# A change to a kernel

A Trainium2 kernel in raw Bass. Each change is traced through the code before it is run; then its result is given, and at the end why.

## The inputs

The reference program's inputs, by name, type and shape:

~~~text
L0_attn_x: float32 [4, 1024, 1024]
L0_attn_wq_w: float32 [1024, 1024]
L0_attn_wq_b: float32 [1024]
L0_attn_wk_w: float32 [1024, 256]
L0_attn_wk_b: float32 [256]
L0_attn_wv_w: float32 [1024, 256]
L0_attn_wv_b: float32 [256]
L0_attn_wo_w: float32 [1024, 1024]
L0_attn_wo_b: float32 [1024]
L0_ffn_router_w: float32 [4, 1024]
L0_ffn_A: float32 [4, 16, 1024]
L0_ffn_B: float32 [4, 1024, 16]
L0_c: float32 [4, 1024]
L0_wmod: float32 [1024, 6144]
~~~

## The kernel

This version passes the check below. Parts that the changes do not touch are left out, as marked.

~~~python
from contextlib import ExitStack
import concourse.bass as bass
from concourse import mybir
ALU = mybir.AluOpType
ACT = mybir.ActivationFunctionType
F32 = mybir.dt.float32
F32R = mybir.dt.float32r
BF16 = mybir.dt.bfloat16
AX_X = mybir.AxisListType.X
P = 128
EPS = 1e-5
GATE_FLOOR = 0.25
def is_int(i, value):
    return isinstance(i, int) and i == value
def adaln_block(nc, x, w_q, w_k, w_v, w_o, b_q, b_k, b_v, b_o, lora_in, lora_out, c_t, w_mod, ident_in, earlier_in, out):
    NTOK, D = x.shape
    NB = c_t.shape[2]
    S = NTOK // NB
    KT = D // P
    NKV = w_k.shape[1]
    HD = 32
    REP = D // NKV
    G = NKV // HD
    E = 4
    R = lora_out.shape[0] // E
    BLK = 512
# ... lines 27 to 29 left out
    NIT = NB * G
    q_hi_d = nc.dram_tensor("q_hi_d", (NIT, P, S), F32, kind="Internal").ap()
# ... lines 32 to 36 left out
    mod_raw_d = nc.dram_tensor("mod_raw_d", (4, NB, D), F32, kind="Internal").ap()
    mod_gate_d = nc.dram_tensor("mod_gate_d", (4, NB, D), F32, kind="Internal").ap()
    with ExitStack() as whole:
        def keep(name, shape, dt):
            return whole.enter_context(nc.sbuf_tensor(name, shape, dt))
        ident = keep("ident", [P, P], F32)
# ... lines 43 to 48 left out
def project(nc, x, w_q, w_k, w_v, b_q, b_k, b_v, c_t, w_mod, ident_in, ident,
            q_hi_d, q_lo_d, k_hi_d, k_lo_d, v_d, mod_raw_d, mod_gate_d):
    NTOK, D = x.shape
    NB = c_t.shape[2]
    KT = D // P
    NKV = w_k.shape[1]
    KVT = NKV // P
    HD = 32
    G = NKV // HD
    NW = D + 2 * NKV
    BLK = 512
    HALF = 256
# ... lines 61 to 67 left out
    OBANKS = 4
# ... lines 69 to 101 left out
    with ExitStack() as ctx:
        def sb(name, shape, dt):
            return ctx.enter_context(nc.sbuf_tensor(name, shape, dt))
        def sem(name):
            return ctx.enter_context(nc.semaphore(name))
# ... lines 107 to 128 left out
        eps = sb("eps", [P, 1], F32)
# ... lines 130 to 132 left out
        t_ps = ctx.enter_context(nc.psum_tensor("t_ps", [P, 2, 512], F32))
        o_ps = ctx.enter_context(nc.psum_tensor("o_ps", [P, OBANKS, 512], F32))
        m_ps = ctx.enter_context(nc.psum_tensor("m_ps", [P, 512], F32))
# ... lines 136 to 150 left out
        waited = sem("waited")
        ln_step = sem("ln_step")
# ... lines 153 to 156 left out
        o_ready = sem("o_ready")
        o_taken = sem("o_taken")
# ... lines 159 to 169 left out
        with nc.Block() as block:
            @block.sync
            def _(sp):
                def fetch(half):
                    if not is_int(half, 0):
                        sp.wait_ge(turned, half * KT)
                    sp.dma_start(xn[:, :, :], x[bass.ds(half * HALF, HALF), :].rearrange("(t p) d -> p t d", p=P))\
                      .then_inc(x_in, 16)
                sp.dma_start(cs[:, :, :], c_t).then_inc(small_in, 16)
                sp.dma_start(ident[:, :], ident_in).then_inc(small_in, 16)
                sp.dma_start(bias_qk[:, 0:QG], b_q).then_inc(small_in, 16)
                sp.dma_start(bias_qk[:, QG:QK], b_k).then_inc(small_in, 16)
                sp.dma_start(bias_v[:, :], b_v.partition_broadcast(P)).then_inc(small_in, 16)
                for ch in range(MOD_CHUNKS):
# ... lines 184 to 189 left out
                    sp.dma_start(stage[:, ch % SLOTS, :], w_mod_t[:, ch // 2, (ch % 2) * D:(ch % 2 + 1) * D])\
# ... lines 191 to 207 left out
                def do(i, b, par, evs, vec):
                    cols = slice(par * BLK, (par + 1) * BLK)
                    for ev in evs:
                        if ev == ("fetch", 0) and is_int(i, 0):
# ... lines 212 to 214 left out
                        elif ev[0] == "group" and ev[1] < QK:
# ... lines 216 to 224 left out
                            sp.dma_start(dst_hi[rows, cols], o_hi[:, g % 2, :].bitcast(F32)).then_inc(qk_out[g % 2], 16)
                            sp.wait_ge(o_lo_done, i * QK + (g + 1))
                            sp.dma_start(dst_lo[rows, cols], o_lo[:, g % 2, :].bitcast(F32)).then_inc(qk_out[g % 2], 16)
                        elif ev[0] == "group":
                            v = ev[1] - QK
                            sp.wait_ge(o_taken, i * NG + (ev[1] + 1))
# ... lines 231 to 233 left out
                        elif ev[0] == "rows":
                            if ev == ("rows", 0) and is_int(vec, 0):
                                sp.wait_ge(wkv_lo_done, KT)
                            sp.wait_ge(stage_used, vec * (2 * SLOTS) + (MOD_CHUNKS + ev[1] * SLOTS))
                            for s in range(SLOTS):
                                sp.dma_start(stage[:, s, :],
                                             w_mod_t[:, ev[1] * SLOTS + s, bass.ds(vec * D + 2 * D, D)])\
                                  .then_inc(stage_in[s], 16)
                        elif ev == ("mod", 1):
                            sp.wait_ge(row_ready, vec + 1)
                            for j in range(4):
                                src = slice(32 * j, 32 * j + 25, 8)
                                for d, t in ((mod_raw_d, mrow), (mod_gate_d, mgate)):
                                    dst = d.rearrange("v b n -> (v b) n")[bass.ds(vec * NB, NB),
# ... lines 248 to 253 left out
                sp.wait_ge(row_out, 16 * 8 * NB)
            @block.scalar
            def _(act):
                act.wait_ge(small_in, 80)
                nc.scalar.activation(ce[:, :, :], cs[:, :, :], ACT.Exp, scale=-1.0).then_inc(c_exp, 1)
                def weights(ch):
                    slot, kt = ch % SLOTS, ch % KT
                    act.wait_ge(stage_in[slot], w_count(ch))
                    cols = slice(0, D) if ch < KT else slice(D, NW)
                    nc.scalar.copy(w_hi[:, kt, cols], stage[:, slot, 0:cols.stop - cols.start])\
                      .then_inc(w_hi_done, 1)
                def do(i, b, par, evs, vec):
                    for ev in evs:
                        if ev[0] == "stats":
                            half = i * 2 + (2 + ev[1])
                            act.wait_ge(stats_done, half + 1)
                            nc.scalar.activation(std[:, :], mv[:, :, 1], ACT.Sqrt, bias=eps[:, 0:1])\
# ... lines 271 to 273 left out
                        elif ev[0] == "turn":
                            hf, kt = ev[1:]
                            tile = tile_at(i, hf, kt)
                            if kt == 0 and hf == 0 and not is_int(i, -1):
                                act.wait_ge(o_ready, i * NG)
                            act.wait_ge(h_ready, tile + 1)
                            nc.scalar.copy(h_hi[:, 1 - par, kt, hf * HALF:(hf + 1) * HALF], h_f[:, bank_at(i, hf, kt), :])\
                              .then_inc(h_hi_done, 1)
                        elif ev[0] == "group" and ev[1] < QK:
                            g = ev[1]
                            act.wait_ge(o_taken, i * NG + (g + 1))
                            act.wait_ge(qk_out[g % 2], i * (32 * QK // 2) + 32 * (g // 2))
                            nc.scalar.copy(o_hi[:, g % 2, :], o_f[:, g % 2, :]).then_inc(o_hi_done, 1)
# ... lines 287 to 289 left out
            def _(pool):
                def weights(ch):
                    slot, kt = ch % SLOTS, ch % KT
                    pool.wait_ge(w_hi_done, ch + 1)
                    nc.gpsimd.tensor_tensor(w_lo[:, kt, D:NW], stage[:, slot, 0:NW - D],
                                            w_hi[:, kt, D:NW].bitcast(F32),
                                            ALU.subtract).then_inc(wkv_lo_done, 1)
                def do(i, b, par, evs, vec):
                    for ev in evs:
                        if ev[0] == "turn":
                            hf, kt = ev[1:]
                            tile = tile_at(i, hf, kt)
                            cols = slice(hf * HALF, (hf + 1) * HALF)
                            pool.wait_ge(h_hi_done, tile + 1)
                            nc.gpsimd.tensor_tensor(h_lo[:, 1 - par, kt, cols], h_f[:, bank_at(i, hf, kt), :],
                                                    h_hi[:, 1 - par, kt, cols].bitcast(F32), ALU.subtract)\
# ... lines 306 to 308 left out
                        elif ev[0] == "group" and ev[1] < QK:
                            g = ev[1]
                            pool.wait_ge(o_hi_done, i * QK + (g + 1))
                            nc.gpsimd.tensor_tensor(o_lo[:, g % 2, :], o_f[:, g % 2, :],
                                                    o_hi[:, g % 2, :].bitcast(F32), ALU.subtract)\
# ... lines 314 to 317 left out
            def _(dve):
                nc.vector.memset(eps[:, :], EPS)
                dve.wait_ge(c_exp, 1)
                nc.vector.tensor_scalar(cr[:, :, :], ce[:, :, :], 1.0, None, ALU.add).then_inc(c_step, 1)
# ... lines 322 to 324 left out
                nc.vector.tensor_tensor(cr[:, :, :], cs[:, :, :], ce[:, :, :], ALU.mult).then_inc(c_step, 1)
                dve.wait_ge(c_step, 3)
                nc.vector.tensor_copy(c_rep[:, :, :].rearrange("p k (b r) -> p k b r", b=NB),
                                      cr[:, :, :].unsqueeze(3).broadcast_to([P, KT, NB, 8])).then_inc(c_done, 1)
                def do(i, b, par, evs, vec):
                    for ev in evs:
                        if ev[0] == "stats":
                            half = i * 2 + (2 + ev[1])
                            xs = normed(i, ev[1])
                            if not is_int(i, -1):
                                dve.wait_ge(x_in, half * 16)
                            else:
                                dve.wait_ge(x1_in if ev[1] else x_in, 16)
                            for t in range(HT):
                                for c in range(2):
                                    last = nc.vector.bn_stats(stats[:, t, c, :], xs[:, t, c * 512:(c + 1) * 512])
                            last.then_inc(ln_step, 1)
                            dve.wait_ge(ln_step, half * 2 + 1)
                            dve.sem_inc(waited, 1)
                            for t in range(HT):
                                last = nc.vector.bn_aggr(mv[:, t, :], stats[:, t, :, :].rearrange("p c s -> p (c s)"))
                            last.then_inc(stats_done, 1)
                        elif ev[0] == "norm":
                            half = i * 2 + (2 + ev[1])
                            dve.wait_ge(std_done, half + 1)
                            nc.vector.reciprocal(rstd[:, :], std[:, :]).then_inc(ln_step, 1)
                            dve.wait_ge(ln_step, half * 2 + 2)
                            for t in range(HT):
                                xs = normed(i, ev[1])[:, t, :]
                                last = nc.vector.tensor_scalar(xs, xs, mv[:, t, 0:1], rstd[:, t:t + 1],
                                                               ALU.subtract, ALU.mult)
                            last.then_inc(xn_ready, 1)
                        elif ev[0] == "shift":
# ... lines 358 to 360 left out
                            m = t_ps[:, 0, :].rearrange("p (c v j b r) -> p v j c b r", c=KT // 2, v=2, j=2, b=NB)
                            nc.vector.tensor_copy(shift[:, :, :].rearrange("p (j c) b -> p j c b", j=2),
                                                  m[:, 0, :, :, :, 0])
                            nc.vector.tensor_scalar(scale1[:, :, :].rearrange("p (j c) b -> p j c b", j=2),
                                                    m[:, 1, :, :, :, 0], 1.0, None, ALU.add).then_inc(mod_step, 1)
                            dve.wait_ge(mod_step, 3)
                        elif ev[0] == "w" and ev[1] < KT:
                            ch = ev[1]
                            dve.wait_ge(w_hi_done, ch + 1)
                            nc.vector.tensor_tensor(w_lo[:, ch, 0:D], stage[:, ch % SLOTS, :],
                                                    w_hi[:, ch, 0:D].bitcast(F32), ALU.subtract)\
                              .then_inc(wq_lo_done, 1)
                        elif ev[0] == "turn":
# ... lines 374 to 377 left out
                            if not (is_int(i, -1) and kt == 0):
                                dve.wait_ge(h_lo_done, tile - 1)
                            at = b + par
                            nc.vector.tensor_scalar(h_f[:, bank, :], t_ps[:, bank, 0:HALF],
                                                    scale1[:, kt, bass.ds(at, 1)], shift[:, kt, bass.ds(at, 1)],
                                                    ALU.mult, ALU.add).then_inc(h_ready, 1)
                        elif ev[0] == "group":
                            g = ev[1]
                            dve.wait_ge(o_ready, i * NG + (g + 1))
                            bank = (par * NG + g) % OBANKS
                            if g < QK:
                                if not (is_int(i, 0) and g < 2):
                                    dve.wait_ge(o_lo_done, i * QK + (g - 1))
                                nc.vector.tensor_scalar(o_f[:, g % 2, :], o_ps[:, bank, :], bias_qk[:, g:g + 1],
                                                        None, ALU.add).then_inc(o_taken, 1)
                            else:
                                v = g - QK
                                dve.wait_ge(v_out[v % 2], i * (16 * VG // 2) + 16 * (v // 2))
                                nc.vector.tensor_tensor(v_f[:, v % 2, :], o_ps[:, bank, 0:NKV], bias_v[:, :],
                                                        ALU.add).then_inc(o_taken, 1)
                        elif ev == ("mod", 1):
# ... lines 399 to 406 left out
                            nc.vector.scalar_tensor_tensor(mmax[:, :], mrow[:, :], 0.0, mmax[:, :], ALU.is_ge, ALU.mult)
                            nc.vector.scalar_tensor_tensor(mmin[:, :], mrow[:, :], 0.0, mmin[:, :], ALU.is_lt, ALU.mult)\
                              .then_inc(row_step, 1)
                            dve.wait_ge(row_step, vec * 3 + 3)
                            nc.vector.tensor_tensor(mgate[:, :], mmax[:, :], mmin[:, :], ALU.add).then_inc(row_ready, 1)
# ... lines 412 to 414 left out
            def _(pe):
                pe.wait_ge(c_done, 1)
                for kt in range(KT):
# ... lines 418 to 420 left out
                    for j in range(4):
                        last = nc.tensor.matmul(m_ps[32 * j:32 * j + 32, :], c_rep[:, kt, :],
                                                stage[:, (2 * kt + j // 2) % SLOTS, (j % 2) * 512:(j % 2 + 1) * 512],
                                                start=kt == 0, stop=kt == KT - 1)
                    last.then_inc(stage_used, 2)
                def first_groups(kt):
                    pe.wait_ge(h_lo_done, 2 * kt + 2)
                    pe.wait_ge(wq_lo_done, kt + 1)
                    for g in range(OBANKS):
                        for n, (h, w) in enumerate(((h_hi, w_hi), (h_hi, w_lo), (h_lo, w_hi))):
                            last = nc.tensor.matmul(o_ps[:, g, :], w[:, kt, g * P:(g + 1) * P], h[:, 0, kt, :],
                                                    start=kt == 0 and n == 0, stop=kt == KT - 1 and n == 2)
                        if kt == KT - 1:
                            last.then_inc(o_ready, 1)
                def do(i, b, par, evs, vec):
                    for ev in evs:
                        if ev[0] == "turn":
                            hf, kt = ev[1:]
                            half = i * 2 + (2 + hf)
                            tile = tile_at(i, hf, kt)
                            pe.wait_ge(xn_ready, half + 1)
                            if not (is_int(i, -1) and kt == 0):
                                pe.wait_ge(h_ready, tile - 1)
                            for t in range(HT):
                                last = nc.tensor.transpose(t_ps[:, bank_at(i, hf, kt), t * P:(t + 1) * P],
                                                           normed(i, hf)[:, t, kt * P:(kt + 1) * P], ident[:, :])
                            last.then_inc(turned, 1)
                        elif ev[0] == "shift":
                            pe.wait_ge(mod_step, 1)
                            for c in range(KT // 2):
                                last = nc.tensor.transpose(t_ps[:, 0, c * P:(c + 1) * P],
                                                           o_f[:, 0, c * P:(c + 1) * P], ident[:, :])
                            last.then_inc(mod_step, 1)
# ... lines 454 to 457 left out
                        elif ev[0] == "group" and is_int(i, 0) and ev[1] < OBANKS:
                            pass
                        elif ev[0] == "group":
# ... lines 461 to 463 left out
                            if is_int(i, 0) and g == QG:
                                pe.wait_ge(wkv_lo_done, KT)
                            pe.wait_ge(o_taken, i * NG + (g - OBANKS + 1))
                            bank = (par * NG + g) % OBANKS
                            for kt in range(KT):
                                for n, (h, w) in enumerate(((h_hi, w_hi), (h_hi, w_lo), (h_lo, w_hi))):
                                    begin, end = kt == 0 and n == 0, kt == KT - 1 and n == 2
                                    if g < QK:
                                        last = nc.tensor.matmul(o_ps[:, bank, :], w[:, kt, g * P:(g + 1) * P],
                                                                h[:, par, kt, :], start=begin, stop=end)
                                    else:
                                        v = g - QK
                                        last = nc.tensor.matmul(o_ps[:, bank, 0:NKV],
                                                                h[:, par, kt, v * P:(v + 1) * P],
                                                                w[:, kt, D + NKV:NW], start=begin, stop=end)
                            last.then_inc(o_ready, 1)
                        elif ev[0] == "mod":
                            part = ev[1]
                            if part == 0 and not (is_int(vec, 0)):
                                pe.wait_ge(row_ready, vec)
                            for s in range(SLOTS):
                                pe.wait_ge(stage_in[s], vec * 32 + (stage_base[s] + 16 * (part + 1)))
                                for j in range(4):
                                    last = nc.tensor.matmul(m_ps[32 * j:32 * j + 32, 0:HALF],
# ... lines 488 to 491 left out
                                last.then_inc(stage_used, 1)
# ... lines 493 to 495 left out
def attend(nc, w_o, ident, wo_hi, wo_lo, q_hi_d, q_lo_d, k_hi_d, k_lo_d, v_d, att_d):
    NIT, _, S = q_hi_d.shape
    HD = 32
    REP = P // HD
    KT = w_o.shape[0] // P
    D = w_o.shape[1]
    SCALE = float(HD) ** -0.5
    QW = 512
# ... lines 504 to 537 left out
    assert all(ring[e][0] == "s" for step in PLAN for _, e in step[1:])
    def exists(pair, e):
        if isinstance(pair, int):
# ... lines 541 to 546 left out
    def below(i, value):
        return isinstance(i, int) and i < value
    with ExitStack() as ctx:
        def sb(name, shape, dt):
            return ctx.enter_context(nc.sbuf_tensor(name, shape, dt))
        def ps(name, shape):
            return ctx.enter_context(nc.psum_tensor(name, shape, F32))
        def sem(name):
            return ctx.enter_context(nc.semaphore(name))
# ... lines 556 to 560 left out
        ones = sb("ones", [P, HD], F32)
# ... lines 562 to 581 left out
        consts = sem("consts")
# ... lines 583 to 612 left out
        with nc.Block() as block:
            @block.sync
            def _(sp):
# ... lines 616 to 637 left out
                for part in range(2):
                    ks = slice(part * KT // 2, (part + 1) * KT // 2)
                    sp.dma_start(p_t[:, ks, 0:D // QW, :],
# ... lines 641 to 643 left out
                def do(pair, slot, it):
# ... lines 645 to 647 left out
                    if slot % 2 == 0 and not is_int(it, NIT - 1):
                        load_k(it + 1, 1 - u)
                    if below(pair, NPAIR - QR + 1) or not isinstance(pair, int):
# ... lines 651 to 653 left out
                    if slot % 2 == 1 and not is_int(it, NIT - 1):
# ... lines 655 to 662 left out
            def _(pool):
                nc.gpsimd.memset(ones[:, :], 1.0)
                nc.gpsimd.memset(m_parts[:, :, :, :], 0.0)
                nc.gpsimd.tensor_copy(ident_b[:, :], ident[:, :]).then_inc(consts, 1)
                for k in range(KT):
                    pool.wait_ge(wo_hi_done, k + 1)
                    nc.gpsimd.tensor_tensor(wo_lo[:, k, :], p_t[:, k, 0:D // QW, :].rearrange("p j n -> p (j n)"),
                                            wo_hi[:, k, :].bitcast(F32), ALU.subtract).then_inc(wo_lo_done, 1)
                def do(pair, slot, it):
                    total = p_sum[:, slot % 2, :, :]
                    for kt in range(1, SUMMED):
# ... lines 674 to 681 left out
                        nc.gpsimd.tensor_tensor(total, before, p_t[:, kt, :, :], ALU.add).then_inc(sum_done, 1)
                pairs(pool, do)
            @block.scalar
            def _(act):
                def put(pair, slot, e):
# ... lines 687 to 694 left out
                    nc.scalar.copy(q_st[STACK:ROWS, slot, jj, :], s_ps[STACK:ROWS, e % 2, :]).then_inc(m_put, 1)
                for k in range(KT):
                    act.wait_ge(wo_in[k // (KT // 2)], 16)
                    nc.scalar.copy(wo_hi[:, k, :], p_t[:, k, 0:D // QW, :].rearrange("p j n -> p (j n)"))\
                      .then_inc(wo_hi_done, 1)
                start(put)
                def take_num(pair):
# ... lines 702 to 704 left out
                    nc.scalar.copy(num_sb[:, :], num_ps[:, :]).then_inc(num_taken, 1)
# ... lines 706 to 727 left out
            def _(dve):
                nc.vector.memset(k_st[STACK:ROWS, :, :].bitcast(F32), 1.0).then_inc(consts, 1)
                dve.wait_ge(consts, 2)
                def entry(pair, slot, e):
# ... lines 732 to 745 left out
                    nc.vector.tensor_scalar(part[0], mx[:, jj, :], -1.0, None, ALU.mult).then_inc(m_step, 1)
                    dve.wait_ge(m_step, base + 1)
                    nc.vector.scalar_tensor_tensor(rest1[:, :], mx[:, jj, :], -1.0, part[0], ALU.mult,
                                                   ALU.subtract).then_inc(m_step, 1)
# ... lines 750 to 752 left out
                    nc.vector.tensor_tensor(rest2[:, :], rest1[:, :], part[1], ALU.subtract).then_inc(m_step, 1)
# ... lines 754 to 756 left out
                def divide(pair, par, piece):
# ... lines 758 to 764 left out
                    elif piece == 2:
                        dve.wait_ge(rden_step, pair * 2 + 1)
                        nc.vector.transpose(rden[:, :], rden_c[:, :].unsqueeze(2).broadcast_to([P, QW // 32, 32]))\
                          .then_inc(rden_step, 1)
                    else:
# ... lines 770 to 773 left out
                        nc.vector.tensor_tensor(a_sb[:, par, :], num_sb[:, :], rden[:, :], ALU.mult)\
# ... lines 775 to 785 left out
            def _(pe):
                pe.wait_ge(consts, 2)
                def entry(pair, slot, e):
                    if not exists(pair, e):
                        return
                    if is_int(pair, NPAIR):
# ... lines 792 to 803 left out
                    if ring[e][0] == "s":
                        jj, t = ring[e][1:]
                        for n in range(NQW):
                            last = nc.tensor.matmul(s_ps[:, e % 2, n * QW:(n + 1) * QW],
# ... lines 808 to 810 left out
                        last.then_inc(s_ready, 1)
                    else:
                        jj = ring[e][1]
                        pe.wait_ge(m_made, pair * HEADS + (jj + 1))
                        for t in range(NKT):
                            last = nc.tensor.matmul(s_ps[:, e % 2, t * P:(t + 1) * P],
                                                    m_parts[:, jj % HEADS, t, :], ident_b[:, :], start=True, stop=True)
                        last.then_inc(m_ready, 1)
# ... lines 819 to 828 left out
                def add_num(pair, slot, s):
# ... lines 830 to 835 left out
                    for c in range(REP):
                        last = nc.tensor.matmul(num_ps[c * HD:(c + 1) * HD, :], v_sb[:, slot // 2, s, :],
                                                p_t[:, s, c, :], start=s == 0, stop=s == NKT - 1)
                    last.then_inc(num_done, 1)
                def add_den(pair, s):
                    if s == SUMMED and not below(pair, 1):
                        pe.wait_ge(den_taken, pair)
                    for c in range(REP):
                        last = nc.tensor.matmul(den_ps[c * HD:(c + 1) * HD, :], ones[:, :], p_t[:, s, c, :],
                                                start=s == SUMMED, stop=False)
                    last.then_inc(den_done, 1)
                def add_sum(pair, par):
                    pe.wait_ge(sum_done, pair * SUMS + SUMS)
                    for c in range(REP):
                        last = nc.tensor.matmul(den_ps[c * HD:(c + 1) * HD, :], ones[:, :], p_sum[:, par, c, :],
                                                start=False, stop=True)
                    last.then_inc(sum_used, 1)
# ... lines 853 to 874 left out
                add_sum(NPAIR - 1, 1)
def finish(nc, x, b_o, lora_in, lora_out, earlier_in, ident, wo_hi, wo_lo, att_d, mod_raw_d, mod_gate_d, out):
    NTOK, D = x.shape
    KT = D // P
    NB = mod_raw_d.shape[1]
    G = att_d.shape[0] // NB
    E = 4
    ER = lora_out.shape[0]
    R = ER // E
    LORA_SCALE = 4.0
# ... lines 885 to 891 stand in the diff
        def ps(name, shape):
            return ctx.enter_context(nc.psum_tensor(name, shape, F32))
# ... lines 894 to 909 stand in the diff
        a_lo = sb("a_lo", [P, 2, KT, P], F32R)
        x_sb = sb("x_sb", [P, 4, D], F32)
        x1 = sb("x1", [P, XR, D], F32)
        xn = sb("xn2", [P, D], F32)
        h_t = sb("h_t", [P, 2, KT, P], F32)
        stats = sb("stats2", [P, 2, 6], F32)
        mv = sb("mv2", [P, 2], F32)
        std = sb("std2", [P, 1], F32)
        rstd = sb("rstd2", [P, 1], F32)
        mid = sb("mid", [P, ER + E], F32)
        above = sb("above", [P, E, E], F32)
        tied = sb("tied", [P, E, E], F32)
        rank = sb("rank", [P, E], F32)
        top = sb("top", [P, 1], F32)
        low = sb("low", [P, E], F32)
        ex = sb("ex", [P, E], F32)
# ... lines 926 to 933 stand in the diff
        d_ps = ps("d_ps", [P, HW])
        MID_T = slice(P, 2 * P)
        bo_in = sem("bo_in")
# ... lines 937 to 944 stand in the diff
        mod_turned = sem("mod_turned")
        a_in = [sem(f"a_in{u}") for u in range(2)]
        x_in = [sem(f"x_in{u}") for u in range(4)]
# ... lines 948 to 953 stand in the diff
        std_done = sem("std2_done")
        xn_ready = sem("xn2_ready")
        waited = sem("waited2")
        waited_pe = sem("waited_pe")
        turned = sem("turned2")
        h_ready = sem("h2_ready")
        mid_ready = sem("mid_ready")
        r_step = sem("r_step")
        low_ready = sem("low_ready")
        ex_done = sem("ex_done")
# ... lines 964 to 969 stand in the diff
        def slots(eng, do):
            for t in range(TPB):
                do(t, 0, t)
            with eng.Fori(1, NB) as b:
                for t in range(TPB):
                    do(b * TPB + t, b, t)
            for t in range(LAG):
                do(NT + t, NB, t)
        LAG = 4
        def tile_of(slot, b, t, lag):
            if isinstance(slot, int) and not 0 <= slot - lag < NT:
                return None
            return slot - lag, (b if t >= lag else b - 1), (t - lag) % TPB
        def batch(table, b):
            return table[:, bass.ds(b, 1), :].rearrange("p b n -> p (b n)")
        with nc.Block() as block:
            @block.sync
            def _(sp):
                for u in range(XR):
# ... lines 989 to 995 stand in the diff
                              .then_inc(mod_in, 16)
                        for b in range(NB):
                            sp.dma_start(ga[:, b, :], mod_gate_d[0, b, :].partition_broadcast(P)).then_inc(ga_in, 16)
# ... lines 999 to 1007 stand in the diff
                    if now:
                        T, b, t = now
                        u = t % 2
                        if not (is_int(T, 0) or is_int(T, 1)):
                            sp.wait_ge(a_lo_done, T - 1)
                        src = att_d.rearrange("i p s -> (i p) s")[bass.ds(b * (G * P), G * P), t * P:(t + 1) * P]
                        sp.dma_start(a_f[:, u, :, :], src.rearrange("(k p) s -> p k s", p=P)).then_inc(a_in[u], 16)
                        if not (isinstance(T, int) and T < 4):
                            sp.wait_ge(x1_ready, T - 3)
                        sp.dma_start(x_sb[:, t % 4, :], x[bass.ds(T * P, P), :]).then_inc(x_in[t % 4], 16)
                def both(slot, b, t):
                    do(slot, b, t)
                    if isinstance(slot, int):
                        tables(slot)
                    old = tile_of(slot, b, t, LAG)
                    if old:
                        T, _, t = old
                        sp.wait_ge(y_ready, T * 2 + 2)
                        sp.dma_start(out[bass.ds(T * P, P), :], x1[:, t % XR, :]).then_inc(y_out[t % XR], 16)
                slots(sp, both)
                for u in range(XR):
                    sp.wait_ge(y_out[u], 16 * NT // XR + 16)
            @block.gpsimd
            def _(pool):
                def do(slot, b, t):
                    now = tile_of(slot, b, t, 0)
                    if now:
                        T, b, t = now
                        u = t % 2
                        pool.wait_ge(a_hi_done, T + 1)
                        nc.gpsimd.tensor_tensor(a_lo[:, u, :, :], a_f[:, u, :, :], a_hi[:, u, :, :].bitcast(F32),
                                                ALU.subtract).then_inc(a_lo_done, 1)
                    if is_int(slot, 2):
                        pool.wait_ge(lora_loaded, LORA_LOADS)
# ... lines 1042 to 1050 stand in the diff
                def do(slot, b, t):
                    now = tile_of(slot, b, t, 0)
                    if now:
                        T, _, tt = now
                        u = tt % 2
                        act.wait_ge(a_in[u], (T - u) * 8 + 16)
                        if not (is_int(T, 0) or is_int(T, 1)):
                            act.wait_ge(o_ready, T * 2 - 2)
                        nc.scalar.copy(a_hi[:, u, :, :], a_f[:, u, :, :]).then_inc(a_hi_done, 1)
                    now = tile_of(slot, b, t, 2)
                    if now:
                        act.wait_ge(var_done, now[0] + 1)
                        nc.scalar.activation(std[:, :], mv[:, 1:2], ACT.Sqrt, bias=eps[:, 0:1]).then_inc(std_done, 1)
                    now = tile_of(slot, b, t, 3)
# ... lines 1065 to 1067 left out
                    now = tile_of(slot, b, t, 2)
                    if now:
                        T, bb, tt = now
                        act.wait_ge(mod_ready, 1)
                        act.wait_ge(turned, T + 1)
                        for kt in range(KT):
                            last = nc.scalar.activation(h_t[:, tt % 2, kt, :], t_ps[:, kt * P:(kt + 1) * P],
                                                        ACT.Identity, bias=batch(shift2, bb)[:, kt:kt + 1],
                                                        scale=batch(scale2, bb)[:, kt:kt + 1])
                        last.then_inc(h_ready, 1)
                    now = tile_of(slot, b, t, 3)
# ... lines 1079 to 1098 stand in the diff
                                        1.0, None, ALU.add).then_inc(mod_ready, 1)
                dve.wait_ge(ga_in, 16 * NB)
                def do(slot, b, t):
                    now = tile_of(slot, b, t, 2)
                    if now:
                        T, bb, tt = now
                        xs = x1[:, tt % XR, :]
# ... lines 1106 to 1112 stand in the diff
                        dve.wait_ge(x1_ready, T + 1)
                        for c in range(2):
                            last = nc.vector.bn_stats(stats[:, c, :], xs[:, c * HW:(c + 1) * HW])
                        last.then_inc(ln_step, 1)
                        dve.wait_ge(ln_step, T * 3 + 2)
                        dve.sem_inc(waited, 1)
                        nc.vector.bn_aggr(mv[:, :], stats[:, :, :].rearrange("p c s -> p (c s)")).then_inc(var_done, 1)
                        dve.wait_ge(std_done, T + 1)
                        nc.vector.reciprocal(rstd[:, :], std[:, :]).then_inc(ln_step, 1)
                        dve.wait_ge(ln_step, T * 3 + 3)
                        if not is_int(T, 0):
# ... lines 1124 to 1129 stand in the diff
                        at = [0]
                        if is_int(T, 0):
                            dve.wait_ge(lora_loaded, LORA_LOADS)
                        def step(ins):
                            at[0] += 1
                            ins.then_inc(r_step, 1)
                            dve.wait_ge(r_step, T * STEPS + at[0])
                        STEPS = 9
                        dve.wait_ge(mid_ready, T + 1)
                        step(nc.vector.tensor_copy(mid[:, :], g_ps[:, 0:ER + E]))
                        logit = mid[:, ER:ER + E]
                        rows = logit.unsqueeze(2).broadcast_to([P, E, E])
                        cols = logit.unsqueeze(1).broadcast_to([P, E, E])
                        nc.vector.tensor_tensor(above[:, :, :], cols, rows, ALU.is_gt)
                        nc.vector.tensor_tensor(tied[:, :, :], cols, rows, ALU.is_equal)
                        step(nc.vector.tensor_reduce(top[:, :], logit, AX_X, ALU.max))
                        nc.vector.tensor_scalar(low[:, :], logit, top[:, 0:1], None, ALU.subtract).then_inc(low_ready, 1)
                        step(nc.vector.tensor_tensor(tied[:, :, :], tied[:, :, :], earlier[:, :, :], ALU.mult))
                        step(nc.vector.tensor_tensor(above[:, :, :], above[:, :, :], tied[:, :, :], ALU.add))
                        step(nc.vector.tensor_reduce(rank[:, :], above[:, :, :], AX_X, ALU.add))
                    now = tile_of(slot, b, t, 4)
                    if now:
                        add(now, 0)
                    if mids:
                        dve.wait_ge(ex_done, T + 1)
                        step(nc.vector.scalar_tensor_tensor(wts[:, :], rank[:, :], 2.0, ex[:, :], ALU.is_lt, ALU.mult))
                        step(nc.vector.reduce_sum(total[:, :], wts[:, :], AX_X))
                        step(nc.vector.reciprocal(top[:, :], total[:, :]))
                        step(nc.vector.tensor_scalar(gate[:, :], wts[:, :], top[:, 0:1], None, ALU.mult))
# ... lines 1159 to 1168 stand in the diff
                    T, _, tt = now
                    cols = slice(half * HW, (half + 1) * HW)
                    dve.wait_ge(d_ready, T * 2 + (half + 1))
                    nc.vector.tensor_tensor(x1[:, tt % XR, cols], d_ps[:, :], x1[:, tt % XR, cols], ALU.add)\
                      .then_inc(y_ready, 1)
# ... lines 1174 to 1180 stand in the diff
                    u = tt % 2
# ... lines 1182 to 1205 stand in the diff
                        project_half(proj, 0)
                        if is_int(proj[0], 0):
                            pe.wait_ge(mod_in, 32)
                            for v in range(2):
                                last = nc.tensor.transpose(t_ps[:, v * P:v * P + NB * KT], mod_rows[:, v, :],
                                                           ident[0:NB * KT, 0:NB * KT])
                            last.then_inc(mod_turned, 1)
                    if mids:
                        T, _, tt = mids
                        if is_int(T, 0):
                            pe.wait_ge(lora_loaded, LORA_LOADS)
                        pe.wait_ge(h_ready, T + 1)
                        if not is_int(T, 0):
                            pe.wait_ge(gmid_taken, T)
                        for k in range(KT):
                            last = nc.tensor.matmul(g_ps[:, 0:P], h_t[:, tt % 2, k, :], down[:, k, :],
                                                    start=k == 0, stop=k == KT - 1)
                        last.then_inc(mid_ready, 1)
                    if add:
                        experts_half(add, 0)
                    if proj:
                        project_half(proj, 1)
                    if turn:
                        T = turn[0]
                        if is_int(T, 0):
                            pe.wait_ge(mod_ready, 1)
                        pe.wait_ge(xn_ready, T + 1)
                        if not is_int(T, 0):
                            pe.wait_ge(h_ready, T)
                        for k in range(KT):
                            last = nc.tensor.transpose(t_ps[:, k * P:(k + 1) * P], xn[:, k * P:(k + 1) * P], ident[:, :])
                        last.then_inc(turned, 1)
                    if mids:
# ... lines 1239 to 1245 stand in the diff
def kernel(L0_attn_x, L0_attn_wq_w, L0_attn_wq_b, L0_attn_wk_w, L0_attn_wk_b, L0_attn_wv_w, L0_attn_wv_b,
           L0_attn_wo_w, L0_attn_wo_b, L0_ffn_router_w, L0_ffn_A, L0_ffn_B, L0_c, L0_wmod):
    import numpy as np
    import concourse.bacc as bacc
    from concourse.bass_utils import run_bass_kernel_spmd
    def tiles(a):
        return np.ascontiguousarray(a.reshape(-1, P, a.shape[-1]).transpose(1, 0, 2))
    x = np.asarray(L0_attn_x)
    bsz, s, d = x.shape
    lora_a, router, lora_b = np.asarray(L0_ffn_A), np.asarray(L0_ffn_router_w), np.asarray(L0_ffn_B)
    e, r, _ = lora_a.shape
# ... lines 1257 to 1259 left out
    arrays = {
# ... lines 1261 to 1266 left out
        "b_o": np.asarray(L0_attn_wo_b).reshape(1, d),
        "lora_in": tiles(down),
        "lora_out": np.ascontiguousarray(lora_b.transpose(0, 2, 1).reshape(e * r, d)),
# ... lines 1270 to 1272 left out
        "earlier_in": np.ascontiguousarray(np.broadcast_to(np.tril(np.ones((e, e), np.float32), -1), (P, e, e))),
# ... lines 1274 to 1281 left out
~~~

## The check

Each version is built for the chip and then run in the instruction-level simulator with its race detector on. The run must end, and the outputs must be finite and agree with the reference within bounds. A version can fail by a data race, a semaphore race, a deadlock, NaN or inf, wrong values, a read of memory that it has not written, or a refusal by the build. The simulator fills memory that was never written with NaN and refuses most reads of bytes that still belong to an earlier tile.

## Change 1, to the kernel above

~~~diff
--- before.py
+++ after.py
@@ -885,7 +885,7 @@
     NT = NTOK // P
     TPB = NT // NB
     HW = 512
-    XR = 8
+    XR = 4
     with ExitStack() as ctx:
         def sb(name, shape, dt):
             return ctx.enter_context(nc.sbuf_tensor(name, shape, dt))
@@ -894,16 +894,16 @@
         def sem(name):
             return ctx.enter_context(nc.semaphore(name))
         ga = sb("ga", [P, NB, D], F32)
-        up = sb("up", [ER, NB, D], F32)
-        up_w = sb("up_w", [ER, D], F32)
+        up_w = sb("up_w", [2 * ER, D], F32)
+        up_hi = sb("up_hi", [2 * ER, NB, D], F32R)
+        up_lo = sb("up_lo", [2 * ER, NB, D], F32R)
+        up_f = sb("up_f", [2 * ER, D], F32)
         down = sb("down", [P, KT, P], F32)
         mod_rows = sb("mod_rows", [NB * KT, 2, P], F32)
         shift2 = sb("shift2", [P, NB, KT], F32)
         scale2 = sb("scale2", [P, NB, KT], F32)
         earlier = sb("earlier", [P, E, E], F32)
-        bo_f = sb("bo_f", [1, D], F32)
-        bo = sb("bo", [P, D], F32R)
-        ones = sb("ones2", [P, P], F32R)
+        bo = sb("bo", [P, D], F32)
         eps = sb("eps2", [P, 1], F32)
         a_f = sb("a_f", [P, 2, KT, P], F32)
         a_hi = sb("a_hi", [P, 2, KT, P], F32R)
@@ -926,8 +926,9 @@
         wts = sb("wts", [P, E], F32)
         total = sb("total", [P, 1], F32)
         gate = sb("gate", [P, E], F32)
-        gmid = sb("gmid", [P, ER], F32)
-        gmid_t = sb("gmid_t", [ER, 2, P], F32)
+        gmid = sb("gmid", [P, 2, ER], F32)
+        gmid_f = sb("gmid_f", [2 * ER, P], F32)
+        gmid_t = sb("gmid_t", [2 * ER, 2, P], F32R)
         o_ps = ps("o2_ps", [P, 2, D])
         t_ps = ps("t2_ps", [P, D])
         g_ps = ps("g_ps", [P, 512])
@@ -937,8 +938,7 @@
         mod_in = sem("mod_in")
         ga_in = sem("ga_in")
         lora_loaded = sem("lora_loaded")
-        LORA_LOADS = 16 * (3 + NB)
-        bo_ready = sem("bo_ready")
+        LORA_LOADS = 16 * (4 + NB)
         mod_ready = sem("mod_ready")
         up_step = sem("up_step")
         consts = sem("consts2")
@@ -948,6 +948,7 @@
         a_hi_done = sem("a_hi_done")
         a_lo_done = sem("a_lo_done")
         o_ready = sem("o2_ready")
+        o_taken = sem("o2_taken")
         x1_ready = sem("x1_ready")
         ln_step = sem("ln2_step")
         var_done = sem("var_done")
@@ -964,6 +965,7 @@
         gmid_ready = sem("gmid_ready")
         gmid_turned = sem("gmid_turned")
         gmid_taken = sem("gmid_taken")
+        gmid_lo_done = sem("gmid_lo_done")
         d_ready = sem("d_ready")
         y_ready = sem("y_ready")
         y_out = [sem(f"y_out{u}") for u in range(XR)]
@@ -989,7 +991,7 @@
                     sp.sem_inc(y_out[u], 16)
                 def tables(slot):
                     if slot == 0:
-                        sp.dma_start(bo_f[:, :], b_o).then_inc(bo_in, 16)
+                        sp.dma_start(bo[:, :], b_o[0, :].partition_broadcast(P)).then_inc(bo_in, 16)
                     if slot == 1:
                         for v in range(2):
                             sp.dma_start(mod_rows[:, v, :], mod_raw_d[1 + v].rearrange("b (k p) -> (b k) p", p=P))\
@@ -999,9 +1001,10 @@
                     if slot == 2:
                         sp.dma_start(down[:, :, :], lora_in).then_inc(lora_loaded, 16)
                         sp.dma_start(earlier[:, :, :], earlier_in).then_inc(lora_loaded, 16)
-                        sp.dma_start(up_w[:, :], lora_out).then_inc(lora_loaded, 16)
+                        for n in range(2):
+                            sp.dma_start(up_w[n * ER:(n + 1) * ER, :], lora_out).then_inc(lora_loaded, 16)
                         for b in range(NB):
-                            sp.dma_start(up[:, b, :], mod_gate_d[3, b, :].partition_broadcast(ER))\
+                            sp.dma_start(up_hi[:, b, :].bitcast(F32), mod_gate_d[3, b, :].partition_broadcast(2 * ER))\
                               .then_inc(lora_loaded, 16)
                 def do(slot, b, t):
                     now = tile_of(slot, b, t, 0)
@@ -1042,9 +1045,18 @@
                         nc.gpsimd.tensor_scalar(up_w[:, :], up_w[:, :], LORA_SCALE, None, ALU.mult)\
                           .then_inc(up_step, 1)
                         pool.wait_ge(up_step, 1)
-                        nc.gpsimd.tensor_tensor(up[:, :, :], up[:, :, :],
-                                                up_w[:, :].unsqueeze(1).broadcast_to([ER, NB, D]), ALU.mult)\
+                        nc.gpsimd.memset(up_lo[ER:2 * ER, :, :].bitcast(F32), 0.0).then_inc(up_step, 1)
+                        pool.wait_ge(up_step, 2)
+                    if isinstance(slot, int) and 2 <= slot < 2 + NB:
+                        bb = slot - 2
+                        nc.gpsimd.tensor_tensor(up_f[:, :], up_hi[:, bb, :].bitcast(F32), up_w[:, :], ALU.mult)\
                           .then_inc(up_step, 1)
+                        pool.wait_ge(up_step, 3 * bb + 3)
+                        nc.gpsimd.tensor_copy(up_hi[:, bb, :], up_f[:, :]).then_inc(up_step, 1)
+                        pool.wait_ge(up_step, 3 * bb + 4)
+                        nc.gpsimd.tensor_tensor(up_lo[0:ER, bb, :], up_f[0:ER, :], up_hi[0:ER, bb, :].bitcast(F32),
+                                                ALU.subtract).then_inc(up_step, 1)
+                        pool.wait_ge(up_step, 3 * bb + 5)
                 slots(pool, do)
             @block.scalar
             def _(act):
@@ -1079,20 +1091,16 @@
                     if now:
                         T, _, tt = now
                         act.wait_ge(gmid_turned, T + 1)
-                        nc.scalar.copy(gmid_t[:, tt % 2, :], g_ps[0:ER, MID_T]).then_inc(gmid_taken, 1)
+                        if not is_int(T, 0):
+                            act.wait_ge(gmid_lo_done, T)
+                        nc.scalar.copy(gmid_t[:, tt % 2, :], g_ps[:, MID_T])
+                        nc.scalar.copy(gmid_f[ER:2 * ER, :], g_ps[ER:2 * ER, MID_T]).then_inc(gmid_taken, 1)
                 act.wait_ge(consts, 1)
                 slots(act, do)
             @block.vector
             def _(dve):
-                nc.vector.memset(eps[:, :], EPS)
-                nc.vector.memset(ones[:, :].bitcast(F32), 1.0)
-                nc.vector.memset(bo[:, :].bitcast(F32), 0.0).then_inc(consts, 1)
-                dve.wait_ge(consts, 1)
+                nc.vector.memset(eps[:, :], EPS).then_inc(consts, 1)
                 dve.wait_ge(bo_in, 16)
-                nc.vector.tensor_copy(bo[0:1, :], bo_f[:, :]).then_inc(bo_ready, 1)
-                dve.wait_ge(bo_ready, 1)
-                nc.vector.tensor_tensor(bo[32:33, :], bo_f[:, :], bo[0:1, :].bitcast(F32), ALU.subtract)\
-                  .then_inc(bo_ready, 1)
                 dve.wait_ge(mod_turned, 1)
                 nc.vector.tensor_copy(shift2[:, :, :].rearrange("p b k -> p (b k)"), t_ps[:, 0:NB * KT])
                 nc.vector.tensor_scalar(scale2[:, :, :].rearrange("p b k -> p (b k)"), t_ps[:, P:P + NB * KT],
@@ -1106,7 +1114,9 @@
                         if not (isinstance(T, int) and T < XR):
                             dve.wait_ge(y_out[tt % XR], (T - tt) * (16 // XR) + 16)
                         dve.wait_ge(o_ready, T * 2 + 2)
-                        nc.vector.tensor_tensor(xs, o_ps[:, tt % 2, :], batch(ga, bb), ALU.mult).then_inc(ln_step, 1)
+                        nc.vector.tensor_tensor(xs, o_ps[:, tt % 2, :], bo[:, :], ALU.add).then_inc(o_taken, 1)
+                        dve.wait_ge(o_taken, T + 1)
+                        nc.vector.tensor_tensor(xs, xs, batch(ga, bb), ALU.mult).then_inc(ln_step, 1)
                         dve.wait_ge(ln_step, T * 3 + 1)
                         dve.wait_ge(x_in[tt % 4], (T - tt % 4) * 4 + 16)
                         nc.vector.tensor_tensor(xs, xs, x_sb[:, tt % 4, :], ALU.add).then_inc(x1_ready, 1)
@@ -1124,6 +1134,13 @@
                             dve.wait_ge(turned, T)
                         nc.vector.tensor_scalar(xn[:, :], xs, mv[:, 0:1], rstd[:, :], ALU.subtract, ALU.mult)\
                           .then_inc(xn_ready, 1)
+                    last_one = tile_of(slot, b, t, 4)
+                    if last_one:
+                        T, _, tt = last_one
+                        dve.wait_ge(gmid_taken, T + 1)
+                        nc.vector.tensor_tensor(gmid_t[ER:2 * ER, tt % 2, :], gmid_f[ER:2 * ER, :],
+                                                gmid_t[ER:2 * ER, tt % 2, :].bitcast(F32), ALU.subtract)\
+                          .then_inc(gmid_lo_done, 1)
                     mids = tile_of(slot, b, t, 3)
                     if mids:
                         T = mids[0]
@@ -1159,10 +1176,11 @@
                         assert at[0] == STEPS
                         if not is_int(T, 0):
                             dve.wait_ge(gmid_turned, T)
-                        nc.vector.tensor_tensor(gmid[:, :].rearrange("p (e r) -> p e r", e=E),
-                                                mid[:, 0:ER].rearrange("p (e r) -> p e r", e=E),
-                                                gate[:, :].unsqueeze(2).broadcast_to([P, E, R]), ALU.mult)\
-                          .then_inc(gmid_ready, 1)
+                        for n in range(2):
+                            last = nc.vector.tensor_tensor(gmid[:, n, :].rearrange("p (e r) -> p e r", e=E),
+                                                           mid[:, 0:ER].rearrange("p (e r) -> p e r", e=E),
+                                                           gate[:, :].unsqueeze(2).broadcast_to([P, E, R]), ALU.mult)
+                        last.then_inc(gmid_ready, 1)
                     if now:
                         add(now, 1)
                 def add(now, half):
@@ -1174,7 +1192,6 @@
                 slots(dve, do)
             @block.tensor
             def _(pe):
-                pe.wait_ge(bo_ready, 2)
                 def project_half(now, half):
                     T, _, tt = now
                     cols = slice(half * HW, (half + 1) * HW)
@@ -1182,24 +1199,28 @@
                     if half == 0:
                         pe.wait_ge(a_lo_done, T + 1)
                         if not (is_int(T, 0) or is_int(T, 1)):
-                            pe.wait_ge(x1_ready, T - 1)
+                            pe.wait_ge(o_taken, T - 1)
                     for k in range(KT):
                         for n, (a, w) in enumerate(((a_hi, wo_hi), (a_hi, wo_lo), (a_lo, wo_hi))):
-                            nc.tensor.matmul(o_ps[:, u, cols], a[:, u, k, :], w[:, k, cols],
-                                             start=(k == 0 and n == 0), stop=False)
-                    nc.tensor.matmul(o_ps[:, u, cols], ones[:, :], bo[:, cols], start=False, stop=True)\
-                      .then_inc(o_ready, 1)
+                            last = nc.tensor.matmul(o_ps[:, u, cols], a[:, u, k, :], w[:, k, cols],
+                                                    start=(k == 0 and n == 0), stop=(k == KT - 1 and n == 2))
+                    last.then_inc(o_ready, 1)
                 def experts_half(now, half):
                     T, bb, tt = now
                     if half == 0:
                         if is_int(T, 0):
-                            pe.wait_ge(up_step, 2)
-                        pe.wait_ge(gmid_taken, T + 1)
+                            pe.wait_ge(up_step, 5)
+                        if is_int(tt, TPB - 1) and isinstance(T, int):
+                            pe.wait_ge(up_step, 3 * NB + 2)
+                        pe.wait_ge(gmid_lo_done, T + 1)
                     if not (is_int(T, 0) and half == 0):
                         pe.wait_ge(y_ready, T * 2 + half)
                     pe.sem_inc(waited_pe, 1)
-                    nc.tensor.matmul(d_ps[:, :], gmid_t[:, tt % 2, :], batch(up, bb)[:, half * HW:(half + 1) * HW],
-                                     start=True, stop=True).then_inc(d_ready, 1)
+                    for n, table in enumerate((up_hi, up_lo)):
+                        last = nc.tensor.matmul(d_ps[:, :], gmid_t[:, tt % 2, :],
+                                                batch(table, bb)[:, half * HW:(half + 1) * HW],
+                                                start=n == 0, stop=n == 1)
+                    last.then_inc(d_ready, 1)
                 def do(slot, b, t):
                     proj, turn, mids, add = (tile_of(slot, b, t, lag) for lag in (1, 2, 3, 4))
                     if proj:
@@ -1239,7 +1260,8 @@
                         T = mids[0]
                         pe.wait_ge(mod_ready, 1)
                         pe.wait_ge(gmid_ready, T + 1)
-                        nc.tensor.transpose(g_ps[0:ER, MID_T], gmid[:, :], ident[:, :]).then_inc(gmid_turned, 1)
+                        nc.tensor.transpose(g_ps[:, MID_T], gmid[:, :, :].rearrange("p n r -> p (n r)"), ident[:, :])\
+                          .then_inc(gmid_turned, 1)
                     if add:
                         experts_half(add, 1)
                 slots(pe, do)
~~~

### Trace

1. The hunks, in order.
 - `XR` goes from 8 to 4, which touches `x1`, `y_out` and every index `% XR`.
 - `up` becomes `up_hi`, `up_lo` and `up_f`; `up_w` doubles its partitions; `bo_f` and `ones` go, and `bo` becomes F32.
 - `gmid` becomes [P, 2, ER], `gmid_f` is new, and `gmid_t` becomes [2*ER, 2, P] in F32R.
 - `LORA_LOADS` becomes 16*(4+NB), `bo_ready` goes, and `o_taken` and `gmid_lo_done` appear.
 - SP broadcasts `b_o` to all partitions, loads `up_w` twice and loads the gate rows into `up_hi`.
 - Pool builds `up_hi` and `up_lo` one batch per slot.
 - ACT makes two copies out of `g_ps`, behind `gmid_lo_done`.
 - DVE loses the bias split, adds `bo`, makes the low half of `gmid_t` and writes `gmid` twice.
 - PE loses the bias matmul, waits on `o_taken`, runs two expert matmuls and transposes all of `gmid`.

2. `XR` and the geometry. The ring is `x1[:, tt % XR, :]`. `project` uses blocks of 512 columns with two `par` values per batch. The original store wait is `(T - tt) * (16 // XR) + 16`. With XR = 8 it needs 16 more per batch, which counts the slot's stores exactly if TPB = 8. With TPB = 4, `y_out[4..7]` would never reach the final `16 * NT // XR + 16`. With TPB = 16, tile 8 would have asked only for the initial 16. So the passing version suggests TPB = 8. The loads need the same multiple of 4: `x_in` waits for `(T - tt % 4) * 4 + 16`.

3. Does the store wait still count right with XR = 4? SP gives each `y_out[u]` an initial 16, and each store adds 16.
 - Tiles 0 to 3 skip the wait.
 - Tile 4: T = 4, tt = 4, index 0, target (4-4)*4+16 = 16. The store of tile 0 out of slot 0 is complete only at 32.
 - Tile 7: index 3, target 16; needed 32.
 - Tile 8: tt = 0, target 8*4+16 = 48; needed 16+32 = 48, which is right.
 - Tile 12: tt = 4, target 48; needed 64.
 The count falls one store short for every tile with tt from 4 to 7. The line uses `tt`, not `tt % XR`; these agreed when XR equalled TPB.

4. Does another edge order tile 0's store before tile 4's write? SP in slot 4 first loads tile 4, then waits `y_ready` for 2 and issues the store of `x1[:, 0, :]`. DVE in slot 6 writes `nc.vector.tensor_tensor(xs, o_ps..., bo...)` with xs = `x1[:, 0, :]`, then writes xs again. Its waits before the first write are `y_out[0] >= 16` and `o_ready >= 10`. `o_ready` comes from PE, whose inputs come from SP's loads through `a_in`, ACT and Pool. Some of those loads are issued after the store, but issue is not completion: the Trainium skill's DMA page says only a DMA's own full completion count shows it finished, and that DMAs on one queue are not ordered by it. The final waits on `y_out` lie at the kernel's tail. Nothing orders the DMA's read of slot 0 before the DVE write.

5. Can the ring stall? Tile T is first written in DVE slot T+2, and tile T-4 has its last add in slot T. The store follows on `y_ready`. The final target is 16*NT/4+16, equal to 16 plus NT/4 stores per slot. No stall; the weak wait only lets more through.

6. `o_taken`. PE for tile T waits for `o_taken >= T - 1`, so tiles to T-2 have left their `o_ps` half. DVE increments it on the bias add, the only PSUM read of that tile. `ln_step` still gets three increments a tile. The added wait `o_taken >= T + 1` stands before the multiply. Closed.

7. Tables. The loads number down, earlier, two `up_w` and NB gates, equal to 4+NB. `up_step` runs 1 (scale), 2 (memset), then 3, 4, 5 for batch 0 and so on. PE waits for 5 before tile 0. Do later batches lack a wait until the last tile? Pool processes the batches in slots 2 onward and waits for each before its next `a_lo_done`. With NB small enough for the static slots, PE reaches batch 1 in slot 12, having waited for `a_lo_done >= 12`, which follows the table work. `up_lo` rows ER to 2*ER are zeroed and the others written, so both tables are fully written.

8. `gmid`. The transpose writes 2*ER partitions into `g_ps[:, MID_T]`, with 2*ER = 128 matching the full slice. ACT writes all of `gmid_t` and the upper half of `gmid_f`; DVE then writes the upper rows as value minus rounded value. PE waits for `gmid_lo_done >= T + 1`. Reuse of a `gmid_t` slot by T follows `gmid_turned >= T + 1`, which PE issues after both expert halves of T-2. `gmid_f` reuse waits for `gmid_lo_done >= T`. The product is hi·hi + lo·hi + hi·lo, as intended.

9. Deadlock through `gmid_lo_done`? In slot s DVE reaches the low-half step after the layer norm of tile s-2, which needs PE's slot s-1 projection and ACT's Sqrt of slot s. It then needs `gmid_taken` of tile s-4 from ACT's slot s-1. PE's first expert half in slot s waits for that step, and none of its inputs needs PE later in slot s. No cycle.

10. Legality. Partition starts are 0 and 64 and input quadrants match; Pool touches SBUF only. The two matmuls into `d_ps` form one group in one bank. The start-up waits for `bo_in`, `mod_turned` and `consts` remain. `x1` shrinks by 16 KiB per partition while `up_lo` and `up_f` grow by 4*NB+4 KiB, less `bo_f` and `ones`; the full total cannot be formed.

11. Weighing. The arithmetic and the new handshakes close. The unchanged `y_out` target is one store short for tt = 4 to 7, first at tile 4 over tile 0. The overlap need not corrupt data in a given timing, but the accesses are unordered on every schedule, so the race detector should report the DVE write against the store's read. A shared-semaphore complaint is less likely, since the targets of tt = 0 to 3 need both stores in full.

Verdict before the run: it fails with a data race (chance of passing: 4 in 100).

### Result

The version failed with a data race.

~~~text
RaceCondition: Single-core race (core 0)
WRITE(x1) without proper synchronization with prior op READ(x1) that updates y_out3 to 128, but this WRITE only waited on y_out3 >= 112. The prior op is SDMA packets on HWDGE queue of SP (qSPDynamicHW) engines 0,1,2,3,4,5,6,7,8,9,10,11,12,13,14,15 (#873 on engine 0).
Prior Instruction I-10528 :  SP DMACopy wait:S[y_ready]>=R[SP_tmp_10525] out=[dt.float32@out_set:R[SP_tmp_10426][[1024, 128], [1, 1024]], R64[SP_bcreg1_lo:SP_bcreg1_hi]] in=[dt.float32@x1_set+3072:[[4096, 128], [1, 1024]], R64[SP_bcreg1_lo:SP_bcreg1_hi]] queue=qSPDynamicHW mode=Copy oob_is_err=True cce_op=AluOpType.bypass single_packet=False ant_dge_precooked=True  update:S[y_out3]+=16
Current Instruction I-12231 : DVE TensorTensor wait:S[o2_ready]>=64 out=[dt.float32@x1_set+3072:[[4096, 128], [1, 1024]]] in=[dt.float32@o2_ps_set+1024:[[2048, 128], [1, 1024]], dt.float32@bo_set:[[1024, 128], [1, 1024]]] op=AluOpType.add  update:S[o2_taken]++1
~~~

## Trying a fix

Step 3 found this. `o2_ready>=64` makes the write tile 31, with `tt` 7: (31-7)*4+16 gives the printed 112, while tile 27's store raises `y_out3` to 128. Subtracting `tt % XR` supplies the missing 16; `x_in` already subtracts its own ring index.

~~~diff
--- before.py
+++ after.py
@@ -1113,5 +1113,5 @@
                         xs = x1[:, tt % XR, :]
                         if not (isinstance(T, int) and T < XR):
-                            dve.wait_ge(y_out[tt % XR], (T - tt) * (16 // XR) + 16)
+                            dve.wait_ge(y_out[tt % XR], (T - tt % XR) * (16 // XR) + 16)
                         dve.wait_ge(o_ready, T * 2 + 2)
                         nc.vector.tensor_tensor(xs, o_ps[:, tt % 2, :], bo[:, :], ALU.add).then_inc(o_taken, 1)
~~~

Tile 4 now waits for 32, tile 12 for 64 and tile 31 for 128, each the full count of the earlier store in its slot; tiles with `tt` below 4 keep their targets. The stronger wait cannot stall: tile T is written in slot T+2, while tile T-4 is finished and stored in slot T. The remaining risk is a second fault in the new `gmid_t` or table handshakes, which the trace found closed. Chance of passing: 90 in 100.

The patched version passed the check.

The run confirms the new target on `y_out` and shows no second fault behind it; the patched version was not run on a chip. The patch cures the fault and keeps `XR = 4` and the rest of the change. Each wait now asks for the completion of the slot's preceding store. Reuse needs only that store's read of `x1` to be over, so for the short targets whose read is ordered by another edge the added count is more than safety asks; tile 31 needs it. The final `y_out` target was already right.

## Why change 1 failed

Unless another edge orders the earlier store's read before the write, a reuse wait must count every earlier store from its slot, so the index subtracted from `T` here must be the ring's own. In the original kernel `XR` and the tiles per batch were both 8, so `tt % XR` was `tt`. The rule is in the code's arithmetic; the Trainium skill's page "DMA: Bandwidth & Descriptors" adds that only the full increment shows a DMA has finished. A chip is exposed too: a late store would write tile 31's values into tile 27's rows.

The trace in hindsight. Step 3 decided it. Step 4 found the right kind of pair, the SP store's read against the DVE bias add, but at a tile where the two are ordered. Step 2's inferred TPB = 8 fits the message.

Step 4 is false where it says that nothing orders tile 0's store before tile 4's write, and so is step 11 where it says that the accesses are unordered on every schedule, first at tile 4. SP loads tile 5 in slot 5, after that store. ACT waits for the full count of `a_in` for tile 5 before its slot 5 Sqrt, and DVE waits for that `std_done` before slot 6. Both transfers are on SP's queue with 128 partitions outermost, and so use all 16 engines. Within one queue of one engine, a later packet's write comes after an earlier packet's read, so the load's completion covers the store's read of `x1`. Step 4's reading of the skill page is therefore too strong: another DMA's full count can show that a read is over.

The same holds for each later short target except tile 31's. SP issues tile 27's store in slot 31 and DVE writes in slot 33, but slot 32 lies in the tail and loads no tile. This agrees with the message naming tile 31 and no earlier tile.

Step 10 left the space total open; the failing version was built and run, which settles it. The handshakes closed in steps 6 to 9 also stand in the patched version, with only the one target changed.

To carry over. When a ring is made shorter than the batch that indexes it, recompute each reuse wait for a tile in the second lap of a batch, comparing its target with the number of completed stores from that slot. A formula using `tt` may have been right only because ring length and tiles per batch were equal.
